# Transformer block: delta-rule attention, memory attention, and LoRA-expert feed-forward layers

A Trainium2 kernel in Tile, and a series of changes to it. Each change is traced through the code, then its result is given.

For each batch item, `first_half` runs a chunked delta-rule attention over four head groups and a top-2 LoRA-expert feed-forward layer, and `second_half` runs a softmax attention mixed with a memory lookup, then the same kind of feed-forward layer. Both are generators, and the driver loop interleaves `second_half` of item `b` with `first_half` of item `b + 1` by the costs that they yield. TensorE does the matmuls and its own transposes into `psA`, `psB` and `psS`, which fill the eight PSUM banks; VectorE, ScalarE and GpSimd do the rest into SBUF. Weights stay resident in `weights`, the residual rotates through three `x` slots, and `pa` and `pb` hold the working tiles of the two halves under tags with fixed slot counts. Semaphores are generated from the tile accesses, and a tile that reuses a slot is first written only after the readers of the slot's earlier tile.

## The inputs

The reference program's inputs, by name, type and shape:

~~~text
L0_attn_a_x: float32 [16, 512, 512]
L0_attn_a_Wq: float32 [512, 512]
L0_attn_a_Wk: float32 [512, 512]
L0_attn_a_Wv: float32 [512, 512]
L0_attn_a_Wbeta: float32 [16, 512]
L0_attn_a_Wg1: float32 [32, 512]
L0_attn_a_Wg2: float32 [512, 32]
L0_attn_a_g_norm: float32 [512]
L0_attn_a_Wo: float32 [512, 512]
L0_attn_b_Wq: float32 [512, 512]
L0_attn_b_Wk: float32 [128, 512]
L0_attn_b_Wv: float32 [128, 512]
L0_attn_b_memory: float32 [128, 128]
L0_attn_b_memory_norm: float32 [128, 1]
L0_attn_b_memory_weight: float32 [1]
L0_ffn_W: float32 [512, 512]
L0_ffn_b: float32 [512]
L0_ffn_lora_A: float32 [8, 16, 512]
L0_ffn_lora_B: float32 [8, 512, 16]
L0_ffn_gate_w: float32 [8, 512]
L0_ffn_gate_b: float32 [8]
~~~

## The kernel

This version passes the check below.

~~~python
from contextlib import ExitStack
import concourse.bass as bass
import concourse.tile as tile
from concourse import mybir
from concourse._compat import with_exitstack
F32 = mybir.dt.float32
AF = mybir.ActivationFunctionType
ALU = mybir.AluOpType
AX = mybir.AxisListType
P = 128
N = 512
D = 512
KC = D // P
TB = N // P
C = 32
NC = N // C
NG = 4
NE = 8
R = 16
QI, NH, DH = 4, 8, 16
NPK = QI * NH // 4
NLEV = 5
BIG = 3.0e38
NTMP = 9
CI = 0
CA = CI + P
CQ = CA + C
CM = CQ + C
CE = CM + NLEV * C
CK = CE + C
CN = CK + 1
CW = CN + NE
def bcast(ap, shape):
    while len(ap.shape) < len(shape):
        ap = ap.unsqueeze(len(ap.shape))
    return ap.broadcast_to(shape)
@with_exitstack
def hybrid_block_kernel(
    ctx: ExitStack,
    tc: tile.TileContext,
    x: bass.AP,
    wq: bass.AP,
    wk: bass.AP,
    wv: bass.AP,
    wo: bass.AP,
    gnorm: bass.AP,
    wbg: bass.AP,
    wg2: bass.AP,
    bwq: bass.AP,
    bwk: bass.AP,
    bwv: bass.AP,
    mem: bass.AP,
    memw: bass.AP,
    fw: bass.AP,
    fag: bass.AP,
    fbt: bass.AP,
    fb: bass.AP,
    fgb: bass.AP,
    consts: bass.AP,
    sel: bass.AP,
    out: bass.AP,
):
    nc = tc.nc
    NB = x.shape[0]
    wp = ctx.enter_context(tc.tile_pool(name="weights", bufs=1))
    xp = ctx.enter_context(tc.tile_pool(name="xp", bufs=3))
    sp = ctx.enter_context(tc.tile_pool(name="small", bufs=2))
    ap = ctx.enter_context(tc.tile_pool(name="pa", bufs=1))
    bp = ctx.enter_context(tc.tile_pool(name="pb", bufs=2))
    psA = ctx.enter_context(tc.tile_pool(name="psA", bufs=2, space=bass.MemoryType.PSUM))
    psB = ctx.enter_context(tc.tile_pool(name="psB", bufs=2, space=bass.MemoryType.PSUM))
    psS = ctx.enter_context(tc.tile_pool(name="psS", bufs=2, space=bass.MemoryType.PSUM))
    def load_x(b):
        t = xp.tile([P, TB, D], F32, tag="x", name=f"x_{b}")
        nc.sync.dma_start(out=t, in_=x[b].rearrange("(t p) d -> p t d", p=P))
        return t
    x_first = load_x(0)
    cst = wp.tile([P, CW], F32, name="cst")
    nc.sync.dma_start(out=cst, in_=consts)
    ident = cst[:, CI : CI + P]
    def weight(name, src, eng):
        t = wp.tile(list(src.shape), F32, name=name)
        eng.dma_start(out=t, in_=src)
        return t
    wbg_s = weight("wbg_s", wbg, nc.scalar)
    mix = wp.tile([97, D + P], F32, name="mix")
    nc.scalar.dma_start(out=mix[0:32, 0:D], in_=wg2)
    nc.scalar.dma_start(out=mix[32:48, 0:D], in_=sel)
    nc.scalar.dma_start(out=mix[64:65, 0:D], in_=fb)
    nc.vector.memset(mix[96:97, 0:P], 0.0)
    nc.scalar.dma_start(out=mix[96:97, P : P + NE], in_=fgb)
    for r in (64, 96):
        nc.vector.memset(mix[r : r + 1, D : D + P], 1.0)
    wq_s = weight("wq_s", wq, nc.sync)
    wk_s = weight("wk_s", wk, nc.scalar)
    wv_s = weight("wv_s", wv, nc.sync)
    wo_s = weight("wo_s", wo, nc.scalar)
    gn_s = weight("gn_s", gnorm, nc.sync)
    fag_s = weight("fag_s", fag, nc.scalar)
    fw_s = weight("fw_s", fw, nc.sync)
    fbt_s = weight("fbt_s", fbt, nc.scalar)
    bwk_s = weight("bwk_s", bwk, nc.sync)
    bwv_s = weight("bwv_s", bwv, nc.scalar)
    bwq_s = weight("bwq_s", bwq, nc.sync)
    mem_s = weight("mem_s", mem, nc.scalar)
    for g in range(NG):
        nc.gpsimd.tensor_tensor(
            wo_s[:, g, :], wo_s[:, g, :], bcast(gn_s[:, g : g + 1], [P, D]), ALU.mult
        )
    eps_ln = wp.tile([P, 1], F32, name="eps_ln")
    nc.vector.memset(eps_ln, 1e-5)
    eps_k = wp.tile([P, 1], F32, name="eps_k")
    nc.vector.memset(eps_k, 4e-6)
    eps_o = wp.tile([P, 1], F32, name="eps_o")
    nc.vector.memset(eps_o, 16e-6)
    mw = wp.tile([P, 2], F32, name="mw")
    nc.sync.dma_start(out=mw[:, 0:1], in_=memw.broadcast_to([P, 1]))
    nc.scalar.activation(mw[:, 0:1], mw[:, 0:1], AF.Tanh, scale=0.5)
    nc.vector.tensor_scalar(mw[:, 1:2], mw[:, 0:1], -0.5, 0.5, ALU.mult, ALU.add)
    nc.vector.tensor_scalar(mw[:, 0:1], mw[:, 0:1], 0.5, 0.5, ALU.mult, ALU.add)
    vaug = wp.tile([P, TB, NH, 32], F32, name="vaug")
    nc.vector.memset(vaug, 0.0)
    nc.vector.memset(vaug[:, :, :, DH : DH + 1], 1.0)
    mxs = []
    for i in range(2):
        m = wp.tile([P, TB, P], F32, name=f"mx_{i}")
        nc.gpsimd.memset(m, 0.0)
        mxs.append(m)
    def layernorm_T(xt, pool, ps, tag, nm):
        xnT = pool.tile([P, KC, N], F32, tag=f"xnT{tag}", name=f"xnT_{nm}", bufs=1)
        st = sp.tile([P, TB, 6], F32, tag=f"st{tag}", name=f"st_{nm}")
        mv = sp.tile([P, TB, 2], F32, tag=f"mv{tag}", name=f"mv_{nm}")
        for t in range(TB):
            nc.vector.bn_stats(st[:, t, :], xt[:, t, :])
            nc.vector.bn_aggr(mv[:, t, :], st[:, t, :])
        rs = sp.tile([P, TB], F32, tag=f"rs{tag}", name=f"rs_{nm}")
        nc.scalar.activation(rs, mv[:, :, 1], AF.Sqrt, bias=eps_ln)
        nc.vector.reciprocal(rs, rs)
        for t in range(TB):
            xn = sp.tile([P, D], F32, tag="xn", name=f"xn_{nm}_{t}")
            nc.vector.tensor_scalar(
                xn, xt[:, t, :], mv[:, t, 0:1], rs[:, t : t + 1], ALU.subtract, ALU.mult
            )
            pt = ps.tile([P, KC, P], F32, tag="b", name=f"pt_{nm}_{t}")
            for k in range(KC):
                nc.tensor.transpose(pt[:, k, :], xn[:, k * P : (k + 1) * P], ident)
            nc.scalar.copy(xnT[:, :, t * P : (t + 1) * P], pt)
            yield 0.3
        return xnT
    def project(pt, w, m0, m1, xnT):
        for k in range(KC):
            nc.tensor.matmul(
                pt, lhsT=w[:, k, m0:m1], rhs=xnT[:, k, :], start=(k == 0), stop=(k == KC - 1)
            )
    def ffn(xt, pool, ps, tag, ttag, nm):
        xnT = yield from layernorm_T(xt, pool, ps, tag, f"f{nm}")
        xa = pool.tile([P, TB, NE, R], F32, tag=ttag[0], name=f"xa_{nm}", bufs=ttag[1])
        lg = sp.tile([P, TB, NE], F32, tag=f"lg{tag}", name=f"lg_{nm}")
        for tp in range(TB // 2):
            pt = ps.tile([P, 2, 256], F32, tag="b", name=f"pxa_{nm}_{tp}")
            for i in range(2):
                t = 2 * tp + i
                o = pt[:, i, 0 : P + NE]
                for k in range(KC):
                    nc.tensor.matmul(
                        o,
                        lhsT=xnT[:, k, t * P : (t + 1) * P],
                        rhs=fag_s[:, k, :],
                        start=(k == 0),
                        stop=False,
                    )
                nc.tensor.matmul(
                    o,
                    lhsT=mix[96:97, D : D + P],
                    rhs=mix[96:97, 0 : P + NE],
                    start=False,
                    stop=True,
                )
            nc.scalar.copy(
                xa[:, 2 * tp : 2 * tp + 2].rearrange("p t e r -> p t (e r)"), pt[:, :, 0:P]
            )
            nc.vector.tensor_copy(lg[:, 2 * tp : 2 * tp + 2, :], pt[:, :, P : P + NE])
            yield 2.5
        sh = [P, TB, NE]
        rank = cst[:, CN : CN + NE].unsqueeze(1).broadcast_to(sh)
        def best(src, n):
            m = sp.tile([P, TB], F32, tag=f"m{n}{tag}", name=f"m{n}_{nm}")
            oh = sp.tile(sh, F32, tag=f"oh{n}{tag}", name=f"oh{n}_{nm}")
            first = sp.tile([P, TB], F32, tag=f"fi{n}{tag}", name=f"fi{n}_{nm}")
            nc.vector.tensor_reduce(m, src, AX.X, ALU.max)
            nc.vector.tensor_tensor(oh, src, bcast(m, sh), ALU.is_equal)
            nc.vector.tensor_tensor(oh, oh, rank, ALU.mult)
            nc.vector.tensor_reduce(first, oh, AX.X, ALU.max)
            nc.vector.tensor_tensor(oh, bcast(first, sh), rank, ALU.is_equal)
            return m, oh
        m1, oh1 = best(lg, 1)
        nc.vector.scalar_tensor_tensor(lg, oh1, -BIG, lg, ALU.mult, ALU.add)
        m2, oh2 = best(lg, 2)
        e2 = sp.tile([P, TB], F32, tag=f"e2{tag}", name=f"e2_{nm}")
        g1 = sp.tile([P, TB], F32, tag=f"g1{tag}", name=f"g1_{nm}")
        nc.vector.tensor_tensor(e2, m2, m1, ALU.subtract)
        nc.scalar.activation(e2, e2, AF.Exp)
        nc.vector.tensor_scalar(g1, e2, 1.0, None, ALU.add)
        nc.vector.reciprocal(g1, g1)
        nc.vector.tensor_tensor(e2, e2, g1, ALU.mult)
        nc.vector.tensor_tensor(oh1, oh1, bcast(g1, sh), ALU.mult)
        nc.vector.tensor_tensor(oh2, oh2, bcast(e2, sh), ALU.mult)
        nc.vector.tensor_tensor(oh1, oh1, oh2, ALU.add)
        xam = xa.rearrange("p t e r -> p (t e) r")
        nc.gpsimd.tensor_tensor(
            xam, xam, bcast(oh1.rearrange("p t e -> p (t e)"), [P, TB * NE, R]), ALU.mult
        )
        yield 0.1
        pt = ps.tile([P, TB, P], F32, tag="b", name=f"pxt_{nm}")
        for t in range(TB):
            nc.tensor.transpose(pt[:, t, :], xa[:, t].rearrange("p e r -> p (e r)"), ident)
        xaT = pool.tile([P, TB, P], F32, tag=ttag[0], name=f"xaT_{nm}", bufs=ttag[1])
        nc.scalar.copy(xaT, pt)
        yield 0.3
        for t in range(TB):
            pt = ps.tile([P, D], F32, tag="b", name=f"pf_{nm}_{t}")
            for k in range(KC):
                nc.tensor.matmul(
                    pt,
                    lhsT=xnT[:, k, t * P : (t + 1) * P],
                    rhs=fw_s[:, k, :],
                    start=(k == 0),
                    stop=False,
                )
            nc.tensor.matmul(
                pt, lhsT=mix[64:65, D : D + P], rhs=mix[64:65, 0:D], start=False, stop=False
            )
            nc.tensor.matmul(pt, lhsT=xaT[:, t, :], rhs=fbt_s, start=False, stop=True)
            nc.vector.tensor_tensor(xt[:, t, :], xt[:, t, :], pt, ALU.add)
            yield 5.0
    def heads(i):
        return slice(32 * i, 32 * i + 32)
    def step(c):
        return slice(C * c, C * c + C)
    def temp(nm):
        return ap.tile([P, NC, C], F32, tag="tmp", name=nm, bufs=NTMP)
    def delta_group(g, xnT, gb, nm):
        nm = f"{nm}_{g}"
        flat = lambda t: t.rearrange("p c d -> p (c d)")
        kq = ap.tile([P, 2, NC, C], F32, tag="kq", name=f"kq_{nm}", bufs=2)
        kn = ap.tile([P, NC, C], F32, tag="kn", name=f"kn_{nm}", bufs=2)
        vb = ap.tile([P, NC, C], F32, tag="vb", name=f"vb_{nm}", bufs=2)
        at = ap.tile([P, NC, C], F32, tag="at", name=f"at_{nm}", bufs=2)
        pt = psA.tile([P, N], F32, tag="b", name=f"pq_{nm}")
        project(pt, wq_s, g * P, (g + 1) * P, xnT)
        th = temp(f"thq_{nm}")
        nc.scalar.activation(flat(th), pt, AF.Tanh, scale=0.5)
        nc.vector.scalar_tensor_tensor(flat(kq[:, 1]), flat(th), 1.0, pt, ALU.add, ALU.mult)
        yield 3.5
        pt = psA.tile([P, N], F32, tag="b", name=f"pk_{nm}")
        project(pt, wk_s, g * P, (g + 1) * P, xnT)
        k2 = temp(f"k2_{nm}")
        nc.scalar.activation(flat(k2), pt, AF.Tanh, scale=0.5)
        nc.vector.scalar_tensor_tensor(flat(k2), flat(k2), 1.0, pt, ALU.add, ALU.mult)
        k2n = temp(f"k2n_{nm}")
        nc.vector.transpose(flat(k2n), flat(k2))
        sq = temp(f"sq_{nm}")
        nc.scalar.activation(flat(sq), flat(k2n), AF.Square)
        rk = sp.tile([P, NC], F32, tag="rk", name=f"rk_{nm}")
        nc.vector.tensor_reduce(rk, sq, AX.X, ALU.add)
        nc.scalar.activation(rk, rk, AF.Sqrt, bias=eps_k)
        nc.vector.reciprocal(rk, rk)
        nc.gpsimd.tensor_tensor(kn, k2n, bcast(rk, [P, NC, C]), ALU.mult)
        kT = temp(f"kT_{nm}")
        nc.vector.transpose(flat(kT), flat(kn))
        yield 3.5
        pt = psA.tile([P, N], F32, tag="b", name=f"pb_{nm}")
        nc.tensor.matmul(
            pt, lhsT=mix[32:48, g * P : (g + 1) * P], rhs=gb[32:48, :], start=True, stop=True
        )
        bt = temp(f"bt_{nm}")
        nc.vector.transpose(flat(bt), pt)
        beta = sp.tile([P, NC], F32, tag="beta", name=f"beta_{nm}")
        nc.vector.tensor_scalar(beta, bt[:, :, 0], 1.0, None, ALU.add)
        yield 0.9
        pt = psA.tile([P, N], F32, tag="b", name=f"pv_{nm}")
        project(pt, wv_s, g * P, (g + 1) * P, xnT)
        nc.vector.transpose(flat(vb), pt)
        nc.gpsimd.tensor_tensor(vb, vb, bcast(beta, [P, NC, C]), ALU.mult)
        kb = temp(f"kb_{nm}")
        nc.gpsimd.tensor_tensor(kb, kn, bcast(beta, [P, NC, C]), ALU.mult)
        nc.vector.transpose(flat(kq[:, 0]), flat(kb))
        yield 3.5
        nat = temp(f"nat_{nm}")
        hc = NC // 2
        for i in range(2):
            pt = psA.tile([P, hc, 2, C], F32, tag="b", name=f"pg_{nm}_{i}")
            for c in range(hc):
                for h in range(4):
                    nc.tensor.matmul(
                        pt[heads(h), c],
                        lhsT=kT[heads(h), i * hc + c, :],
                        rhs=kq[heads(h), :, i * hc + c, :],
                        start=True,
                        stop=True,
                    )
            cs = slice(i * hc, (i + 1) * hc)
            sh = [P, hc, C]
            nc.vector.tensor_tensor(
                nat[:, cs], pt[:, :, 0], cst[:, CA : CA + C].unsqueeze(1).broadcast_to(sh), ALU.mult
            )
            nc.vector.tensor_tensor(
                at[:, cs], pt[:, :, 1], cst[:, CQ : CQ + C].unsqueeze(1).broadcast_to(sh), ALU.mult
            )
            yield 2.0
        sh = [P, NC, C]
        def level(l):
            nl = temp(f"nl_{nm}_{l}")
            m = cst[:, CM + l * C : CM + (l + 1) * C].unsqueeze(1).broadcast_to(sh)
            nc.gpsimd.tensor_tensor(nl, nat, m, ALU.mult)
            return nl
        xi = ap.tile([P, NC, C], F32, tag="xi", name=f"xi_{nm}", bufs=2)
        ti = temp(f"ti_{nm}")
        n0 = level(0)
        nc.gpsimd.tensor_tensor(
            xi, n0, cst[:, CE : CE + C].unsqueeze(1).broadcast_to(sh), ALU.add
        )
        nc.vector.transpose(flat(ti), flat(xi))
        def block_products(lhs, rhs, n):
            pt = psA.tile([P, NC, C], F32, tag="b", name=n)
            for c in range(NC):
                for h in range(4):
                    nc.tensor.matmul(
                        pt[heads(h), c, :],
                        lhsT=lhs[heads(h), c, :],
                        rhs=rhs[heads(h), c, :],
                        start=True,
                        stop=True,
                    )
            return pt
        for l in range(1, NLEV):
            nl = level(l)
            pt = block_products(nl, ti, f"py_{nm}_{l}")
            y = temp(f"y_{nm}_{l}")
            nc.scalar.copy(y, pt)
            yield 4.0
            pt = block_products(xi, y, f"pz_{nm}_{l}")
            nc.vector.tensor_tensor(ti, ti, pt, ALU.add)
            nc.vector.transpose(flat(xi), flat(ti))
            yield 4.0
        pt = block_products(kb, xi, f"pw_{nm}")
        nc.scalar.mul(kq[:, 0], pt, -1.0)
        yield 4.0
        return kq, kn, vb, at, xi
    def first_half(b, xt):
        nm = f"a{b}"
        xnT = yield from layernorm_T(xt, ap, psA, "A", nm)
        pt = psA.tile([48, N], F32, tag="b", name=f"pbg_{nm}")
        project(pt, wbg_s, 0, 48, xnT)
        gb = ap.tile([48, N], F32, tag="gb", name=f"gb_{nm}", bufs=1)
        nc.scalar.copy(gb[0:32, :], pt[0:32, :])
        nc.scalar.activation(gb[32:48, :], pt[32:48, :], AF.Tanh, scale=0.5)
        yield 3.5
        for p in range(NG // 2):
            pn = f"{nm}_{p}"
            og = ap.tile([P, NC, 2, C], F32, tag="og", name=f"og_{pn}", bufs=1)
            grp = []
            for i in range(2):
                g = 2 * p + i
                grp.append((yield from delta_group(g, xnT, gb, nm)))
                pt = psA.tile([P, N], F32, tag="b", name=f"pgt_{pn}_{i}")
                nc.tensor.matmul(
                    pt, lhsT=mix[0:32, g * P : (g + 1) * P], rhs=gb[0:32, :], start=True, stop=True
                )
                gt = temp(f"gt_{pn}_{i}")
                nc.scalar.activation(gt.rearrange("p c d -> p (c d)"), pt, AF.Tanh, scale=0.5)
                nc.vector.transpose(og[:, :, i, :], gt)
                yield 0.9
            ss = sp.tile([P, NC, 2], F32, tag="ss", name=f"ss_{pn}")
            st = None
            po = None
            hc = NC // 2
            for c in range(NC):
                pu = psA.tile([P, 2, 2, C], F32, tag="b", name=f"pu_{pn}_{c}")
                for i, (kq, kn, vb, at, xi) in enumerate(grp):
                    for h in range(4):
                        nc.tensor.matmul(
                            pu[heads(h), 0, i, :],
                            lhsT=xi[heads(h), c, :],
                            rhs=vb[heads(h), c, :],
                            start=True,
                            stop=(c == 0),
                        )
                    if c:
                        for h in range(4):
                            nc.tensor.matmul(
                                pu[heads(h), 0, i, :],
                                lhsT=kq[heads(h), 0, c, :],
                                rhs=st[heads(h), i, :],
                                start=False,
                                stop=True,
                            )
                u = sp.tile([P, 2, C], F32, tag="u", name=f"u_{pn}_{c}", bufs=3)
                nc.scalar.copy(u, pu[:, 0])
                yield 1.0
                sn = None
                if c < NC - 1:
                    for i, (kq, kn, vb, at, xi) in enumerate(grp):
                        for h in range(4):
                            nc.tensor.matmul(
                                pu[heads(h), 1, i, :],
                                lhsT=kn[heads(h), c, :],
                                rhs=u[heads(h), i, :],
                                start=True,
                                stop=True,
                            )
                    sn = sp.tile([P, 2, C], F32, tag="state", name=f"state_{pn}_{c}", bufs=3)
                    if c:
                        nc.vector.tensor_tensor(sn, st, pu[:, 1], ALU.add)
                    else:
                        nc.vector.tensor_copy(sn, pu[:, 1])
                if c % hc == 0:
                    po = psA.tile([P, hc, 2, C], F32, tag="b", name=f"po_{pn}_{c}")
                for i, (kq, kn, vb, at, xi) in enumerate(grp):
                    if c:
                        for h in range(4):
                            nc.tensor.matmul(
                                po[heads(h), c % hc, i, :],
                                lhsT=kq[heads(h), 1, c, :],
                                rhs=st[heads(h), i, :],
                                start=True,
                                stop=False,
                            )
                    for h in range(4):
                        nc.tensor.matmul(
                            po[heads(h), c % hc, i, :],
                            lhsT=at[heads(h), c, :],
                            rhs=u[heads(h), i, :],
                            start=(c == 0),
                            stop=True,
                        )
                st = sn
                if c % hc == hc - 1:
                    cs = slice(c + 1 - hc, c + 1)
                    o = og[:, cs].rearrange("p c i d -> p (c i d)")
                    nc.vector.scalar_tensor_tensor(
                        o, o, 1.0, po.rearrange("p c i d -> p (c i d)"), ALU.add, ALU.mult
                    )
                    sq = temp(f"sqo_{pn}_{c}")
                    nc.scalar.activation(sq.rearrange("p c d -> p (c d)"), o, AF.Square)
                    nc.vector.tensor_reduce(
                        ss[:, cs].rearrange("p c i -> p (c i)"), sq, AX.X, ALU.add
                    )
                yield 1.5
            ssf = ss.rearrange("p c i -> p (c i)")
            nc.scalar.activation(ssf, ssf, AF.Sqrt, bias=eps_o, scale=1.0 / C)
            nc.vector.reciprocal(ssf, ssf)
            ogf = og.rearrange("p c i d -> p (c i) d")
            nc.gpsimd.tensor_tensor(ogf, ogf, bcast(ssf, [P, 2 * NC, C]), ALU.mult)
            ogT = ap.tile([P, 2, NC, C], F32, tag="kq", name=f"ogT_{pn}", bufs=2)
            for i in range(2):
                nc.vector.transpose(ogT[:, i], og[:, :, i, :])
            yield 0.1
            for t in range(TB):
                pt = psA.tile([P, D], F32, tag="b", name=f"pwo_{pn}_{t}")
                for i in range(2):
                    nc.tensor.matmul(
                        pt,
                        lhsT=ogT[:, i, 4 * t : 4 * t + 4, :],
                        rhs=wo_s[:, 2 * p + i, :],
                        start=(i == 0),
                        stop=(i == 1),
                    )
                nc.vector.tensor_tensor(xt[:, t, :], xt[:, t, :], pt, ALU.add)
                yield 1.7
        yield from ffn(xt, ap, psA, "A", ("tmp", NTMP), nm)
    def second_half(b, xt):
        nm = f"b{b}"
        xnT = yield from layernorm_T(xt, bp, psB, "B", nm)
        kTs = []
        for hf in range(2):
            pt = psB.tile([P, N], F32, tag="b", name=f"pk_{nm}_{hf}")
            project(pt, bwk_s, hf * P, (hf + 1) * P, xnT)
            kT = bp.tile([P, N], F32, tag="kT", name=f"kT_{nm}_{hf}", bufs=2)
            nc.scalar.activation(kT, pt, AF.Identity, bias=cst[:, CK : CK + 1])
            kTs.append(kT)
            yield 3.5
        pt = psB.tile([P, TB, NH * DH], F32, tag="b", name=f"pv_{nm}")
        for t in range(TB):
            for k in range(KC):
                nc.tensor.matmul(
                    pt[:, t, :],
                    lhsT=xnT[:, k, t * P : (t + 1) * P],
                    rhs=bwv_s[:, k, :],
                    start=(k == 0),
                    stop=(k == KC - 1),
                )
        nc.vector.tensor_copy(
            vaug.rearrange("p t h d -> p (t h) d")[:, :, 0:DH],
            pt.rearrange("p t (h d) -> p (t h) d", d=DH),
        )
        yield 3.5
        for qi in range(QI):
            sigs = []
            for hf in range(2):
                pk = 2 * qi + hf
                pn = f"{nm}_{pk}"
                kT = kTs[hf]
                pt = psB.tile([P, N], F32, tag="b", name=f"pq_{pn}")
                project(pt, bwq_s, pk * P, (pk + 1) * P, xnT)
                qT = bp.tile([P, N], F32, tag="qT", name=f"qT_{pn}", bufs=2)
                nc.scalar.copy(qT, pt)
                e = bp.tile([P, N], F32, tag="e", name=f"e_{pn}", bufs=2)
                nc.vector.tensor_scalar(e, qT, 0.0, None, ALU.min)
                nc.scalar.activation(e, e, AF.Exp)
                nc.gpsimd.tensor_scalar(e, e, 1.0, -1.0, ALU.mult, ALU.add)
                sg = bp.tile([P, N], F32, tag="sg", name=f"sg_{pn}", bufs=3)
                nc.vector.scalar_tensor_tensor(sg, qT, 0.0, e, ALU.max, ALU.add)
                sigs.append(sg)
                yield 3.5
                mx = mxs[pk % 2]
                for jp in range(2):
                    for qc in range(TB):
                        sc = psS.tile([P, 2, N], F32, tag="s", name=f"s1_{pn}_{jp}_{qc}")
                        for j in range(2):
                            hs = heads(2 * jp + j)
                            nc.tensor.matmul(
                                sc[:, j, :],
                                lhsT=qT[hs, qc * P : (qc + 1) * P],
                                rhs=kT[hs, :],
                                start=True,
                                stop=True,
                            )
                        c0 = 64 * jp + DH
                        nc.vector.tensor_reduce(
                            mx[:, qc, c0 : c0 + 33 : 32], sc, AX.X, ALU.max, negate=True
                        )
                        yield 1.2
                pt = psB.tile([P, N], F32, tag="b", name=f"pm_{pn}")
                for qc in range(TB):
                    nc.tensor.transpose(pt[:, qc * P : (qc + 1) * P], mx[:, qc, :], ident)
                qA = bp.tile([P, N], F32, tag="qA", name=f"qA_{pn}", bufs=2)
                nc.vector.tensor_tensor(qA, qT, pt, ALU.add)
                yield 0.3
                av = psB.tile([P, N], F32, tag="b", name=f"av_{pn}")
                for jp in range(2):
                    for kc in range(TB):
                        sc = psS.tile([P, 2, N], F32, tag="s", name=f"s2_{pn}_{jp}_{kc}")
                        for j in range(2):
                            hs = heads(2 * jp + j)
                            nc.tensor.matmul(
                                sc[:, j, :],
                                lhsT=kT[hs, kc * P : (kc + 1) * P],
                                rhs=qA[hs, :],
                                start=True,
                                stop=True,
                            )
                        pr = bp.tile([P, 2, N], F32, tag="pr", name=f"pr_{pn}_{jp}_{kc}", bufs=2)
                        nc.scalar.activation(pr, sc, AF.Exp, scale=0.25)
                        yield 1.2
                        for j in range(2):
                            h = 4 * hf + 2 * jp + j
                            nc.tensor.matmul(
                                av[heads(2 * jp + j), :],
                                lhsT=vaug[:, kc, h, :],
                                rhs=pr[:, j, :],
                                start=(kc == 0),
                                stop=(kc == TB - 1),
                            )
                        yield 1.2
                avs = bp.tile([P, N], F32, tag="e", name=f"avs_{pn}", bufs=2)
                nc.scalar.copy(avs, av)
                pt = psB.tile([P, TB, 4, 32], F32, tag="b", name=f"po_{pn}")
                for t in range(TB):
                    nc.tensor.transpose(
                        pt[:, t].rearrange("p j d -> p (j d)"), avs[:, t * P : (t + 1) * P], ident
                    )
                rd = sp.tile([P, TB, 4], F32, tag="rd", name=f"rd_{pn}")
                nc.vector.reciprocal(rd, pt[:, :, :, DH])
                nc.vector.tensor_scalar(rd, rd, mw[:, 1:2], None, ALU.mult)
                tp = bp.tile([P, TB, 4, DH], F32, tag="e", name=f"tp_{pn}", bufs=2)
                nc.vector.tensor_tensor(
                    tp, pt[:, :, :, 0:DH], bcast(rd, [P, TB, 4, DH]), ALU.mult
                )
                c0 = pk * 4 * DH
                xs = xt[:, :, c0 : c0 + 4 * DH]
                nc.gpsimd.tensor_tensor(xs, xs, tp.rearrange("p t j d -> p t (j d)"), ALU.add)
                yield 0.3
            pm = psS.tile([P, TB, 256], F32, tag="s", name=f"pmem_{nm}_{qi}")
            for t in range(TB):
                for hf in range(2):
                    nc.tensor.matmul(
                        pm[:, t, 0 : P + 1],
                        lhsT=sigs[hf][:, t * P : (t + 1) * P],
                        rhs=mem_s[:, hf, :],
                        start=(hf == 0),
                        stop=(hf == 1),
                    )
            rm = sp.tile([P, TB], F32, tag="rm", name=f"rm_{nm}_{qi}")
            nc.vector.reciprocal(rm, pm[:, :, P])
            nc.vector.tensor_scalar(rm, rm, mw[:, 0:1], None, ALU.mult)
            tm = bp.tile([P, TB, P], F32, tag="e", name=f"tm_{nm}_{qi}", bufs=2)
            nc.vector.tensor_tensor(tm, pm[:, :, 0:P], bcast(rm, [P, TB, P]), ALU.mult)
            xs = xt[:, :, qi * P : (qi + 1) * P]
            nc.gpsimd.tensor_tensor(xs, xs, tm, ALU.add)
            yield 1.7
        yield from ffn(xt, bp, psB, "B", ("e", 2), nm)
        nc.scalar.dma_start(out=out[b].rearrange("(t p) d -> p t d", p=P), in_=xt)
    def alone(gen):
        return sum(gen)
    xt = x_first
    cost_a = alone(first_half(0, xt))
    cost_b = None
    for b in range(NB):
        x_next = load_x(b + 1) if b + 1 < NB else None
        second = second_half(b, xt)
        if x_next is None:
            alone(second)
            break
        first = first_half(b + 1, x_next)
        spent = [0.0, 0.0]
        total = [cost_a, cost_b or cost_a]
        live = [first, second]
        while any(live):
            i = min((i for i in range(2) if live[i]), key=lambda i: spent[i] / total[i])
            try:
                spent[i] += next(live[i])
            except StopIteration:
                live[i] = None
        cost_b = spent[1]
        xt = x_next
def _layout(inputs):
    import numpy as np
    i = {k.removeprefix("L0_"): np.asarray(v) for k, v in inputs.items()}
    def rows(a):
        return np.ascontiguousarray(a.reshape(-1, P, a.shape[1]).transpose(1, 0, 2))
    def padded(a, groups):
        z = np.zeros((a.shape[0], groups, 32), a.dtype)
        z[:, :, :DH] = a.reshape(a.shape[0], groups, DH)
        return z.reshape(a.shape[0], groups * 32)
    mem = np.concatenate([i["attn_b_memory"], i["attn_b_memory_norm"]], axis=1)
    memp = np.zeros((NH, 32, P + 1), mem.dtype)
    memp[:, :DH] = mem.reshape(NH, DH, P + 1)
    p, t = np.arange(P)[:, None] % C, np.arange(C)[None, :]
    cst = np.zeros((P, CW), np.float32)
    cst[:, CI : CI + P] = np.eye(P)
    cst[:, CA : CA + C] = np.where(p < t, -1.0, 0.0)
    cst[:, CQ : CQ + C] = p <= t
    for l in range(NLEV):
        same = (p >> (l + 1)) == (t >> (l + 1))
        cst[:, CM + l * C : CM + (l + 1) * C] = same & ((t >> l) % 2 == 1) & ((p >> l) % 2 == 0)
    cst[:, CE : CE + C] = p == t
    cst[:, CK] = p[:, 0] == DH
    cst[:, CN : CN + NE] = NE - np.arange(NE)
    sel = np.repeat(np.eye(4 * NG, dtype=np.float32), C, axis=1)
    return {
        "x": i["attn_a_x"],
        "wq": rows(i["attn_a_Wq"].T),
        "wk": rows(i["attn_a_Wk"].T),
        "wv": rows(i["attn_a_Wv"].T),
        "wo": rows(i["attn_a_Wo"].T),
        "gnorm": np.ascontiguousarray(i["attn_a_g_norm"].reshape(NG, P).T),
        "wbg": rows(np.concatenate([i["attn_a_Wg1"], i["attn_a_Wbeta"]], axis=0).T),
        "wg2": np.ascontiguousarray(i["attn_a_Wg2"].T),
        "bwq": rows(padded(i["attn_b_Wq"].T, QI * NH)),
        "bwk": rows(padded(i["attn_b_Wk"].T, NH)),
        "bwv": rows(i["attn_b_Wv"].T),
        "mem": rows(memp.reshape(NH * 32, P + 1)),
        "memw": i["attn_b_memory_weight"].reshape(1, 1),
        "fw": rows(i["ffn_W"].T),
        "fag": rows(
            np.concatenate([i["ffn_lora_A"].reshape(NE * R, D), i["ffn_gate_w"]], axis=0).T
        ),
        "fbt": np.ascontiguousarray(i["ffn_lora_B"].transpose(0, 2, 1).reshape(NE * R, D)),
        "fb": i["ffn_b"].reshape(1, D),
        "fgb": i["ffn_gate_b"].reshape(1, NE),
        "consts": cst,
        "sel": sel,
    }
def _program(arrays):
    import numpy as np
    import concourse.bacc as bacc
    nc = bacc.Bacc("TRN2", target_bir_lowering=False, num_devices=1)
    args, maps = [], {}
    for name, a in arrays.items():
        a = np.ascontiguousarray(a)
        maps[f"in_{name}_dram"] = a
        args.append(
            nc.dram_tensor(
                f"in_{name}_dram", a.shape, mybir.dt.from_np(a.dtype), kind="ExternalInput"
            ).ap()
        )
    args.append(nc.dram_tensor("out_dram", arrays["x"].shape, F32, kind="ExternalOutput").ap())
    with tile.TileContext(nc) as tc:
        hybrid_block_kernel(tc, *args)
    return nc, maps
def kernel(**inputs):
    from concourse.bass_utils import run_bass_kernel_spmd
    nc, maps = _program(_layout(inputs))
    r = run_bass_kernel_spmd(nc, [maps], core_ids=[0])
    return r.results[0]["out_dram"]
~~~

## The check

Each version is built for the chip and then run in the instruction-level simulator with its race detector on. The run must end, and the outputs must be finite and agree with the reference within bounds. A version can fail by a data race (a PSUM bank conflict among them), a semaphore race, a deadlock, NaN or inf, wrong values, a read of memory that it has not written, or a refusal by the build. The simulator fills memory that was never written with NaN and refuses most reads of bytes that still belong to an earlier tile. Tile gives a tile its slot at its first write; tiles of one tag take their slots in the order in which the code first writes them, while other ready work may be reordered; a deadlock over slots is found when the kernel is built.

## Change 1, to the kernel above

~~~diff
--- before.py
+++ after.py
@@ -238,7 +238,7 @@
     def step(c):
         return slice(C * c, C * c + C)
     def temp(nm):
-        return ap.tile([P, NC, C], F32, tag="tmp", name=nm, bufs=NTMP)
+        return ap.tile([P, NC, C], F32, tag="tmp", name=nm, bufs=9)
     def delta_group(g, xnT, gb, nm):
         nm = f"{nm}_{g}"
         flat = lambda t: t.rearrange("p c d -> p (c d)")
@@ -452,7 +452,7 @@
             nc.vector.reciprocal(ssf, ssf)
             ogf = og.rearrange("p c i d -> p (c i) d")
             nc.gpsimd.tensor_tensor(ogf, ogf, bcast(ssf, [P, 2 * NC, C]), ALU.mult)
-            ogT = ap.tile([P, 2, NC, C], F32, tag="kq", name=f"ogT_{pn}", bufs=2)
+            ogT = ap.tile([P, 2, NC, C], F32, tag="ogT", name=f"ogT_{pn}", bufs=1)
             for i in range(2):
                 nc.vector.transpose(ogT[:, i], og[:, :, i, :])
             yield 0.1
~~~

The change moves `ogT` from the two-slot `kq` tag to its own one-slot `ogT` tag, and writes the `bufs` of `temp` as 9 instead of `NTMP`. Two things are to be checked: whether the SBUF pools fit in a partition with the slot of `ogT` added, and whether the `wo_s` matmuls finish reading one pair's `ogT` before the next pair's transposes write it.

The SBUF pools open in the order `weights`, `xp`, `small`, `pa`, `pb`. The SBUF page of the Trainium skill gives 224 KiB per partition less 16 KiB of descriptor scratch, so 208 KiB. With slots padded to 32 bytes, `weights` takes 82048 bytes, `xp` 24576 and `small` 9280, together 113.19 KiB.

In `pa`, `xnTA` takes 8 KiB, nine `tmp` slots 18, two `kq` slots 8, `kn`, `vb`, `at` and `xi` 16, `gb` 2 and `og` 4, which is 56. The literal 9 equals `NTMP`, and the `kq` tile of `delta_group` still asks for `bufs=2`, so nothing shrinks. `ogT` is 2*16*32*4 = 4096 bytes, so `pa` becomes 60 KiB and at most 34.81 KiB remain. `pb` needs 8 for `xnTB`, 4 each for `kT`, `qT`, `e` and `qA`, 6 for `sg` and 8 for `pr`: 38 KiB. It cannot be placed.

The `wo_s` matmuls of pair 0 precede pair 1's transposes in the code, and the single slot passes on only after those reads. That order is sound, but the build stops at `pb`.

Verdict: the build refuses it.

Result: the version was refused by the build.

~~~text
ValueError: Not enough space for pool "pb" with 38 kb per partition, max_allocated=0 in MemoryType.SB. There was 34.65625 kb per partition left
  Pool allocated at kernel.py:69
  line 694, in kernel: nc, maps = _program(_layout(inputs))
  line 690, in _program: hybrid_block_kernel(tc, *args)
~~~

## Change 2, to the kernel above

~~~diff
--- before.py
+++ after.py
@@ -573,7 +573,7 @@
                 rd = sp.tile([P, TB, 4], F32, tag="rd", name=f"rd_{pn}")
                 nc.vector.reciprocal(rd, pt[:, :, :, DH])
                 nc.vector.tensor_scalar(rd, rd, mw[:, 1:2], None, ALU.mult)
-                tp = bp.tile([P, TB, 4, DH], F32, tag="e", name=f"tp_{pn}", bufs=2)
+                tp = bp.tile([P, TB, 4, DH], F32, tag="tp", name=f"tp_{pn}", bufs=1)
                 nc.vector.tensor_tensor(
                     tp, pt[:, :, :, 0:DH], bcast(rd, [P, TB, 4, DH]), ALU.mult
                 )
~~~

The change moves `tp` from the two-slot `e` tag to its own one-slot `tp` tag. Two things are to be checked: whether the `nc.gpsimd.tensor_tensor` add into `xs` has read `tp` before the next `pk` writes that slot, and whether the SBUF pools fit in a partition with the slot of `tp` added beside the two `e` slots.

Within one `pk`, `nc.vector.tensor_tensor` writes `tp`, and `nc.gpsimd.tensor_tensor(xs, xs, tp.rearrange("p t j d -> p t (j d)"), ALU.add)` is its only reader. Both stand before the next `pk` in the code. The next `tp` takes the slot at its first write, which waits until that add has released it, and the add needs nothing from the later `pk`. One slot is enough for the order.

For the space, the Trainium skill's SBUF page leaves 224 - 16 = 208 KiB per partition, 212992 bytes. With slots padded to 32 bytes, `weights` takes 82048, `xp` 24576, `small` 9280 and `pa` 57344, so at most 39744 remain for `pb`.

`pb` held 8 KiB for `xnTB`, 4 each for `kT`, `qT`, `e` and `qA`, 6 for `sg` and 8 for `pr`: 38912 bytes. `e` keeps both slots, because `avs`, `tm` and others still use them. `tp` adds 4*4*16*4 = 1024, giving 39936 bytes, at least 192 more than remain. The pool `pb` does not fit.

Verdict: the build refuses it.

Result: the version was refused by the build.

~~~text
ValueError: Not enough space for pool "pb" with 39 kb per partition, max_allocated=0 in MemoryType.SB. There was 38.65625 kb per partition left
  Pool allocated at kernel.py:69
  line 694, in kernel: nc, maps = _program(_layout(inputs))
  line 690, in _program: hybrid_block_kernel(tc, *args)
~~~

## Change 3, to the kernel above

~~~diff
--- before.py
+++ after.py
@@ -538,6 +538,17 @@
                 nc.vector.tensor_tensor(qA, qT, pt, ALU.add)
                 yield 0.3
                 av = psB.tile([P, N], F32, tag="b", name=f"av_{pn}")
+                def values(jp, kc, pr):
+                    for j in range(2):
+                        h = 4 * hf + 2 * jp + j
+                        nc.tensor.matmul(
+                            av[heads(2 * jp + j), :],
+                            lhsT=vaug[:, kc, h, :],
+                            rhs=pr[:, j, :],
+                            start=(kc == 0),
+                            stop=(kc == TB - 1),
+                        )
+                behind = None
                 for jp in range(2):
                     for kc in range(TB):
                         sc = psS.tile([P, 2, N], F32, tag="s", name=f"s2_{pn}_{jp}_{kc}")
@@ -551,18 +562,12 @@
                                 stop=True,
                             )
                         pr = bp.tile([P, 2, N], F32, tag="pr", name=f"pr_{pn}_{jp}_{kc}", bufs=2)
-                        nc.scalar.activation(pr, sc, AF.Exp, scale=0.25)
-                        yield 1.2
-                        for j in range(2):
-                            h = 4 * hf + 2 * jp + j
-                            nc.tensor.matmul(
-                                av[heads(2 * jp + j), :],
-                                lhsT=vaug[:, kc, h, :],
-                                rhs=pr[:, j, :],
-                                start=(kc == 0),
-                                stop=(kc == TB - 1),
-                            )
-                        yield 1.2
+                        nc.scalar.activation(pr, sc, AF.Exp, scale=DH**-0.5)
+                        if behind:
+                            values(*behind)
+                        behind = jp, kc, pr
+                        yield 2.4
+                values(*behind)
                 avs = bp.tile([P, N], F32, tag="e", name=f"avs_{pn}", bufs=2)
                 nc.scalar.copy(avs, av)
                 pt = psB.tile([P, TB, 4, 32], F32, tag="b", name=f"po_{pn}")
~~~

The change issues each `vaug` matmul pair one step late through `values`, after the next `pr` is written, merges two yields and writes 0.25 as `DH**-0.5`. Two things are to be checked: whether the matmuls reading a `pr` precede the write that reuses its slot among two, and whether every step reaches `av` once, with its own start and stop flags, before `avs` copies it.

`pr` has two slots, and the eight steps of a `pk` write it in the order of `jp` and `kc`. Step n writes its `pr` with `nc.scalar.activation`, and then `values(*behind)` issues the reads of step n-1. The slot that step n reuses belonged to step n-2, whose matmuls were issued in step n-1, before this activation. At most two `pr` tiles are live, and those matmuls wait only for instructions already issued, so no circle forms. The last `values(*behind)` reads its `pr` before the next `pk` begins.

`behind` is `None` only at the first step, so the loop makes seven calls and the call after it the eighth. Each carries its own `jp, kc, pr`, and `hf` and `av` do not change within a `pk`. Each quadrant `heads(2 * jp + j)` gets `kc` 0 to 3 in order, with start at 0 and stop at 3; the PSUM page of the Trainium skill limits a clear to the written quadrants. `nc.scalar.copy(avs, av)` follows the eighth call and depends on its writes. `DH**-0.5` is 0.25, and 2.4 equals the two merged yields.

Verdict: it passes the check.

Result: the version passed the check.
